# Layer-0 aggregation split over two PSUM banks, and the first remainder of the phase-0 three-way bf16 split moved from GpSimd to VectorE with ScalarE's slot reordered

A Trainium2 kernel in raw Bass, reviewed for correctness before it was run.

## The reference

~~~python
import numpy as np
import jax
import jax.numpy as jnp
def _softmax(x, axis=-1):
    return jax.nn.softmax(x, axis=axis)
def _gelu(x):
    return jax.nn.gelu(x, approximate=True)
def _silu(x):
    return jax.nn.silu(x)
def _sigmoid(x):
    return jax.nn.sigmoid(x)
def _layernorm(x, axis=-1, eps=1e-05):
    m = jnp.mean(x, axis=axis, keepdims=True)
    v = jnp.var(x, axis=axis, keepdims=True)
    return (x - m) / jnp.sqrt(v + eps)
def _scatter_add(tgt, idx, src, axis=0):
    return tgt.at[idx].add(src)
def _segment_sum(src, seg, n):
    return jax.ops.segment_sum(src, seg, n)
kernel_name = 'mk_gnn_ffn_d1_gnn_r8_8cf8da'
def setup_inputs(seed: int=0):
    np.random.seed(seed)
    _w = jnp.asarray
    def _rec_inputs():
        import jax
        import jax.numpy as jnp
        _gk = jax.random.key(seed)
        x = -0.0002117 + 1 * jax.random.normal(jax.random.fold_in(_gk, 1), (12500, 256), jnp.float32)
        src = jax.random.randint(jax.random.fold_in(_gk, 2), (200000,), 0, 12500, jnp.int32)
        dst = jnp.minimum((12500 * jax.random.uniform(jax.random.fold_in(_gk, 3), (200000,)) ** 2.0).astype(jnp.int32), 99999)
        _o = jnp.argsort(dst, stable=True)
        src = src[_o]
        dst = dst[_o]
        return (x, src, dst)
    x, src, dst = _rec_inputs()
    def _L0_gnn_setup():
        import jax, jax.numpy as jnp
        import numpy as np
        N_NODES = 12500
        N_EDGES = 200000
        D = 256
        def _sage_layer(x, src, dst, inv_deg, W_self, W_neigh, b):
            agg = jax.ops.segment_sum(x[src], dst, num_segments=N_NODES)
            mean = agg * inv_deg[:, None]
            return x @ W_self + mean @ W_neigh + b
        key = jax.random.key(seed)
        ks = jax.random.split(key, 16)
        inp = {'features': jax.random.normal(ks[0], (N_NODES, D), dtype=jnp.float32), 'src': jax.random.randint(ks[1], (N_EDGES,), 0, N_NODES, dtype=jnp.int32), 'dst': jax.random.randint(ks[2], (N_EDGES,), 0, N_NODES, dtype=jnp.int32)}
        scale = 1.0 / np.sqrt(D)
        for i in range(3):
            inp[f'W{i}_self'] = jax.random.normal(ks[3 + 4 * i], (D, D), dtype=jnp.float32) * scale
            inp[f'W{i}_neigh'] = jax.random.normal(ks[4 + 4 * i], (D, D), dtype=jnp.float32) * scale
            inp[f'b{i}'] = jnp.zeros((D,), dtype=jnp.float32)
        return inp
    _L0_gnn_all = _L0_gnn_setup()
    _L0_gnn_in = {k: v for k, v in _L0_gnn_all.items() if k in ('W0_self', 'W0_neigh', 'b0', 'W1_self', 'W1_neigh', 'b1', 'W2_self', 'W2_neigh', 'b2')}
    del _L0_gnn_all
    def _L0_ffn_setup():
        import jax, jax.numpy as jnp
        import numpy as np
        B, S, D = (8, 512, 256)
        H = 4 * D
        CAPACITY = 0.5
        key = jax.random.key(seed)
        ks = jax.random.split(key, 6)
        x = jax.random.normal(ks[0], (B, S, D), dtype=jnp.float32)
        attention_mask = jnp.zeros((B, 1, 1, S), dtype=jnp.float32)
        wr = jax.random.normal(ks[1], (D, 1), dtype=jnp.float32) * 0.02
        br = jnp.zeros((1,), dtype=jnp.float32)
        w1 = jax.random.normal(ks[2], (D, H), dtype=jnp.float32) * 0.02
        b1 = jnp.zeros((H,), dtype=jnp.float32)
        w2 = jax.random.normal(ks[3], (H, D), dtype=jnp.float32) * 0.02
        b2 = jnp.zeros((D,), dtype=jnp.float32)
        return {'x': x, 'attention_mask': attention_mask, 'wr': wr, 'br': br, 'w1': w1, 'b1': b1, 'w2': w2, 'b2': b2}
    _L0_ffn_all = _L0_ffn_setup()
    _L0_ffn_in = {k: v for k, v in _L0_ffn_all.items() if k in ('attention_mask', 'wr', 'br', 'w1', 'b1', 'w2', 'b2')}
    del _L0_ffn_all
    return {'x': x, 'src': src, 'dst': dst, 'L0_gnn_W0_self': _L0_gnn_in['W0_self'], 'L0_gnn_W0_neigh': _L0_gnn_in['W0_neigh'], 'L0_gnn_b0': _L0_gnn_in['b0'], 'L0_gnn_W1_self': _L0_gnn_in['W1_self'], 'L0_gnn_W1_neigh': _L0_gnn_in['W1_neigh'], 'L0_gnn_b1': _L0_gnn_in['b1'], 'L0_gnn_W2_self': _L0_gnn_in['W2_self'], 'L0_gnn_W2_neigh': _L0_gnn_in['W2_neigh'], 'L0_gnn_b2': _L0_gnn_in['b2'], 'L0_ffn_attention_mask': _L0_ffn_in['attention_mask'], 'L0_ffn_wr': _L0_ffn_in['wr'], 'L0_ffn_br': _L0_ffn_in['br'], 'L0_ffn_w1': _L0_ffn_in['w1'], 'L0_ffn_b1': _L0_ffn_in['b1'], 'L0_ffn_w2': _L0_ffn_in['w2'], 'L0_ffn_b2': _L0_ffn_in['b2']}
def reference(x, src, dst, L0_gnn_W0_self, L0_gnn_W0_neigh, L0_gnn_b0, L0_gnn_W1_self, L0_gnn_W1_neigh, L0_gnn_b1, L0_gnn_W2_self, L0_gnn_W2_neigh, L0_gnn_b2, L0_ffn_attention_mask, L0_ffn_wr, L0_ffn_br, L0_ffn_w1, L0_ffn_b1, L0_ffn_w2, L0_ffn_b2):
    import jax
    import jax.numpy as jnp
    def _L0_gnn_ref(features, src, dst, W0_self, W0_neigh, b0, W1_self, W1_neigh, b1, W2_self, W2_neigh, b2):
        import jax, jax.numpy as jnp
        import numpy as np
        N_NODES = 12500
        N_EDGES = 200000
        D = 256
        def _sage_layer(x, src, dst, inv_deg, W_self, W_neigh, b):
            agg = jax.ops.segment_sum(x[src], dst, num_segments=N_NODES)
            mean = agg * inv_deg[:, None]
            return x @ W_self + mean @ W_neigh + b
        deg = jax.ops.segment_sum(jnp.ones_like(src, dtype=features.dtype), dst, num_segments=N_NODES)
        inv_deg = 1.0 / jnp.maximum(deg, 1.0)
        h = _sage_layer(features, src, dst, inv_deg, W0_self, W0_neigh, b0)
        h = jax.nn.relu(h)
        h = _sage_layer(h, src, dst, inv_deg, W1_self, W1_neigh, b1)
        h = jax.nn.relu(h)
        h = _sage_layer(h, src, dst, inv_deg, W2_self, W2_neigh, b2)
        return h
    def _L0_ffn_ref(x, attention_mask, wr, br, w1, b1, w2, b2):
        import jax, jax.numpy as jnp
        import numpy as np
        B, S, D = (8, 512, 256)
        H = 4 * D
        CAPACITY = 0.5
        b, s, d = x.shape
        weights = (jnp.einsum('bsd,do->bso', x, wr) + br)[..., 0]
        k = max(1, int(CAPACITY * s))
        kk = k - 1 if k > 1 else 1
        _, idx = jax.lax.top_k(weights, k)
        sel_idx = idx[:, :kk]
        sel = jnp.take_along_axis(x, sel_idx[:, :, None], axis=1)
        h = jax.nn.gelu(jnp.einsum('bkd,dh->bkh', sel, w1) + b1)
        y = jnp.einsum('bkh,hd->bkd', h, w2) + b2
        w_sel = jnp.take_along_axis(weights, sel_idx, axis=1)
        y = y * w_sel[..., None]
        batch_idx = jnp.arange(b)[:, None]
        processed = jnp.zeros_like(x).at[batch_idx, sel_idx].set(y)
        return processed + x
    x = x + _L0_gnn_ref(_layernorm(x, axis=-1), src, dst, L0_gnn_W0_self, L0_gnn_W0_neigh, L0_gnn_b0, L0_gnn_W1_self, L0_gnn_W1_neigh, L0_gnn_b1, L0_gnn_W2_self, L0_gnn_W2_neigh, L0_gnn_b2)
    x = x + _L0_ffn_ref(_layernorm(x, axis=-1)[None], L0_ffn_attention_mask, L0_ffn_wr, L0_ffn_br, L0_ffn_w1, L0_ffn_b1, L0_ffn_w2, L0_ffn_b2)[0]
    return x
_drawn_inputs = setup_inputs
def setup_inputs(seed=0):
    import zlib
    import numpy as np
    out = dict(_drawn_inputs(seed))
    spreads = {'L0_gnn_b0': (0.0, 0.1),
     'L0_gnn_b1': (0.0, 0.1),
     'L0_gnn_b2': (0.0, 0.1),
     'L0_ffn_b1': (0.0, 0.8),
     'L0_ffn_b2': (0.0, 0.8)}
    factors = {'L0_ffn_wr': 3.464, 'L0_ffn_w1': 7.937, 'L0_ffn_w2': 7.428}
    for name, (base, spread) in spreads.items():
        noise = np.random.default_rng([zlib.crc32(name.encode()), seed]).standard_normal(out[name].shape)
        drawn = base * np.exp(spread * noise) if base else spread * noise
        out[name] = jnp.asarray(drawn.astype(out[name].dtype))
    for name, factor in factors.items():
        out[name] = (out[name] * factor).astype(out[name].dtype)
    return out
~~~

## The kernel before

This version passed the check below.

Parts that the change does not touch are left out, as marked.

~~~python
from contextlib import ExitStack
import numpy as np
import concourse.bass as bass
from concourse import mybir
ALU = mybir.AluOpType
ACT = mybir.ActivationFunctionType
AX = mybir.AxisListType
F32 = mybir.dt.float32
BF16 = mybir.dt.bfloat16
I32 = mybir.dt.int32
P = 128
PARTS = 3
GROUP = 4
RING = 32
RING_BLOCKS = RING // GROUP
LN_EPS = 1e-5
LAYERS = 3
PEEL = 6
LAST_LOOPED = 96
BATCH = 4
FIN_BUFS = 12
def gnn_ffn_program(nc, x, src, dst, w_self, w_neigh, b_gnn, wr, br, w1, b1, w2, b2, out):
    N, D = x.shape
    E = src.shape[0]
    H = w1.shape[1]
    KD, KH = D // P, H // P
    NT = -(-N // P)
    TAIL_ROWS = N - (NT - 1) * P
    TILES = -(-E // P)
    TAIL_EDGES = E - (TILES - 1) * P
    BLOCKS = -(-TILES // GROUP)
    TURN_TILES = RING
    HALF_TILES = TURN_TILES // 2
    HALF_BLOCKS = HALF_TILES // GROUP
    PADDED = -(-TILES // TURN_TILES) * TURN_TILES
    PADDED_BLOCKS = PADDED // GROUP
    TURNS_PER_LAYER = PADDED // TURN_TILES
    FULL_TURNS = BLOCKS // RING_BLOCKS
    LAST_BLOCKS = BLOCKS - FULL_TURNS * RING_BLOCKS
    PAIRS = BLOCKS + NT - 1
    CHUNKS = -(-PADDED // P)
    WHOLE = TILES // P
    SELECTED = max(1, N // 2) - 1
    DIGIT = 3
    TRIALS = 2 ** DIGIT - 1
    ROUNDS = (6, 6, 5)
    BATCHES = NT // BATCH + 1
    BLOCK_BITS = BLOCKS.bit_length()
    assert 3 * BLOCK_BITS < 31 and NT % 2 == 0
    assert NT == LAST_LOOPED + 2 and BATCHES % 4 == 1 and RING >= 4 * BATCH and PAIRS % RING_BLOCKS == 0 and FULL_TURNS == TURNS_PER_LAYER - 1
    FFN_ROUNDS = 6
# ... lines 52 to 56 left out
    table = [nc.dram_tensor(f"table{l}", (N, PARTS * D), BF16).ap() for l in range(LAYERS)]
    idx_dram = nc.dram_tensor("idx_dram", (P, PADDED + TURN_TILES), I32).ap()
    yw_dram = nc.dram_tensor("yw_dram", (N, D), F32).ap()
    with ExitStack() as ctx:
        def sb(name, shape, dt=F32):
            return ctx.enter_context(nc.sbuf_tensor(name, shape, dt))
        def psum(name, shape):
            return ctx.enter_context(nc.psum_tensor(name, shape, F32))
        def sem(name):
            return ctx.enter_context(nc.semaphore(name))
# ... lines 67 to 111 left out
        fin = [area[:, k * BATCH * D:(k + 1) * BATCH * D].rearrange("p (b d) -> p b d", d=D)
               for area, bufs in ((gath[:].rearrange("p r d -> p (r d)").bitcast(F32), FIN_BUFS),)
               for k in range(bufs)]
        assert len(fin) == FIN_BUFS
        part, trial, gains = (stats4[0][:].rearrange("p b s -> p (b s)")[:, k * TRIALS:(k + 1) * TRIALS]
                              for k in range(3))
        sel = inv_deg
        agg = [psum(f"agg{p}", [P, 512]) for p in range(2)]
        ids_ps = psum("ids_ps", [P, 512])
        window_ids = [ids_ps[:, p * P:(p + 1) * P] for p in range(2)]
        tp = psum("tp", [P, KD, 256])
        hid = psum("hid", [P, 2, 512])
        y0 = psum("y0", [P, 512])
        yb = [y0[:], hid[:, 0, :]]
        rest4 = [hidT[p][:].rearrange("p k n -> p (k n)").rearrange("p (b d) -> p b d", d=D) for p in range(2)]
        zT = [hidT[p][:, 0:2 * KD, :] for p in range(2)]
        totals_ps = agg[0][:, 0:TRIALS]
        hT = hid[:, 1, 0:KD * P].rearrange("p (k n) -> p k n", k=KD)
        FREE_WINDOWS = 48
        at = [FREE_WINDOWS * D]
        def scratch(cols, dt=F32):
            a = resid[:].rearrange("p n d -> p (n d)")[:, at[0]:at[0] + cols]
            at[0] += cols
            return a if dt == F32 else a.bitcast(dt)
        last_dst = scratch(BLOCKS, I32)
        last_win = scratch(BLOCKS, I32)
# ... lines 138 to 173 left out
        sd4_ready = sem("sd4_ready")
        rstd4_ready = sem("rstd4_ready")
        ln_ready = sem("ln_ready")
        hi4_ready = sem("hi4_ready")
        rest4_ready = sem("rest4_ready")
        mid4_ready = sem("mid4_ready")
        lo4_ready = sem("lo4_ready")
        shift4_ready = sem("shift4_ready")
        half_added = sem("half_added")
        slots_stored = [sem(f"slots_stored{k}") for k in range(4)]
        mean_ready = sem("mean_ready")
        ln_copied = sem("ln_copied")
        z_tp_ready = sem("z_tp_ready")
        zT_ready = sem("zT_ready")
        hT_ready = sem("hT_ready")
        x_loaded = [sem(f"x_loaded{p}") for p in range(2)]
        stats_ready = sem("stats_ready")
        mv_ready = sem("mv_ready")
        sd_ready = sem("sd_ready")
        rstd_ready = sem("rstd_ready")
        deg_ready = sem("deg_ready")
        inv_ready = sem("inv_ready")
        o_ready = sem("o_ready")
# ... lines 197 to 224 left out
        N_CONSTS = 10
        N_WEIGHTS = 16 * (2 * (LAYERS - 1) + LAYERS + 5)
# ... lines 227 to 238 left out
        def exists(n):
            return not isinstance(n, int) or 0 <= n < NT
        def earlier(half, p, delay):
            return half - (delay - p + 1) // 2
        def col(n):
            return bass.ds(n, 1) if not isinstance(n, int) else slice(n, n + 1)
        def window_rows(t, n):
# ... lines 246 to 256 left out
        TURNS = LAST_LOOPED // (FIN_BUFS * BATCH)
        def over_batches(eng, slot, first, last):
            if first == 0:
                for q in range(4):
# ... lines 261 to 266 left out
            if last > BATCHES // 4:
                for q in range(4):
                    slot(BATCHES // 4, q)
        def batch(turn, q, delay):
            b = turn * 4 + (q - delay)
            return None if isinstance(b, int) and not 0 <= b < BATCHES else b
        def batch_windows(b):
            n = b * BATCH
            return range(n, NT) if isinstance(b, int) and b == BATCHES - 1 else [n + i for i in range(BATCH)]
        def batch_turn(turn, q, delay, scale):
            return turn * scale + (scale if q >= delay else 0)
        def window_span(t, n):
# ... lines 279 to 281 left out
        def _(sp):
            def load_x(turn, q):
# ... lines 284 to 288 left out
                if isinstance(b, int) and b == BATCHES - 1:
                    sp.wait_ge(pad_ready, 1)
                    for k, n in enumerate(batch_windows(b)):
                        sp.wait_ge(x0_loaded[k], turn * 16)
                        sp.dma_start(resid[0:rows(n), n, :], window_rows(x, n)).then_inc(x0_loaded[k], 16)
                else:
                    sp.dma_start(resid[:, bass.ds(b * BATCH, BATCH), :], window_span(x, b * BATCH)
# ... lines 296 to 312 left out
            for l in range(LAYERS):
# ... lines 314 to 317 left out
                if l:
                    sp.dma_start(bias[:, l - 1, :], b_gnn[l].partition_broadcast(P)).then_inc(w_loaded, 16)
            sp.dma_start(w2_sb[:], w2.rearrange("(k p) n -> p k n", p=P)).then_inc(w_loaded, 16)
            sp.dma_start(b2_sb[:], b2.partition_broadcast(P)).then_inc(w_loaded, 16)
# ... lines 322 to 336 left out
            for layer in range(LAYERS):
                def relay_turn(it, blocks):
                    for h in range(2):
                        for q in range(h * HALF_BLOCKS, (h + 1) * HALF_BLOCKS):
                            if q < blocks:
                                turns = FULL_TURNS + (q < LAST_BLOCKS)
                                sp.wait_ge(landed[q], it * (16 * GROUP) + 16 * GROUP * (layer * turns + 1))
                            sp.sem_inc(rows_ready, 1)
                        sp.dma_start(idx_ring[:, h, :],
# ... lines 346 to 353 left out
            for p in range(2):
                sp.wait_ge(yw_stored[p], 16 * (FIN_BUFS * BATCH // 2))
            def load_batch(it, k):
                sp.dma_start(fin[k], window_span(yw_dram, it * (FIN_BUFS * BATCH) + k * BATCH)
# ... lines 358 to 370 left out
                sp.dma_start(fin[p][0:rows(n), 0, :], window_rows(yw_dram, n)).then_inc(fin_loaded[p], 16)
        @block.gpsimd
        def _(pool):
            g = nc.gpsimd
            small = dict(allow_small_or_imprecise_dtypes=True)
            g.iota(iota_row[:], [[1, P]], base=0, channel_multiplier=0, **small).then_inc(consts, 1)
            g.iota(iota_col[:], [[1, 1]], base=0, channel_multiplier=1, **small).then_inc(consts, 1)
            g.iota(window_base[:], [[P, NT]], base=0, channel_multiplier=0, **small).then_inc(consts, 1)
            g.iota(node_rev[:], [[-P, NT]], base=N, channel_multiplier=-1, **small).then_inc(consts, 1)
            def batch_tiles(b, q, delay):
                cols, k = len(batch_windows(b)), (q - delay) % 4
                return cols, resid[:, bass.ds(b * BATCH, cols), :], gath[:, k * BATCH:k * BATCH + cols, :]
            def first_rest(turn, q):
                b, p = batch(turn, q, 2), q % 2
                if b is None:
                    return
                cols, ln, parts = batch_tiles(b, q, 2)
                pool.wait_ge(hi4_ready, turn * 4 + (q - 1))
                if not isinstance(b, int) or b >= 2:
                    pool.wait_ge(lo4_ready, turn * 4 + (q - 3))
                g.tensor_tensor(rest4[p][:, 0:cols, :], ln, parts[:, :, 0:D], ALU.subtract).then_inc(rest4_ready, 1)
            def slot_phase0(turn, q):
                first_rest(turn, q)
            over_batches(pool, slot_phase0, 0, BATCHES)
            for layer in range(LAYERS):
                if layer:
                    for p in range(2):
                        pool.wait_ge(stored[p], 16 * (NT // 2) * layer)
                else:
                    for k in range(4):
                        pool.wait_ge(slots_stored[k], 16 * (1 + BATCHES // 4 + (k < 2)))
                def gather_turn(it, blocks):
                    for h in range(2):
                        pool.wait_ge(idx_loaded[h], it * 16 + 16 * (layer * TURNS_PER_LAYER + 1))
                        for q in range(h * HALF_BLOCKS, min((h + 1) * HALF_BLOCKS, blocks)):
                            pool.wait_ge(slots_free, it * RING_BLOCKS + (layer * PADDED_BLOCKS + q + 1))
                            pool.sem_inc(pool_turn, 1)
                            for j in range(q * GROUP, (q + 1) * GROUP):
# ... lines 409 to 416 left out
        def _(pe):
# ... lines 418 to 427 left out
            for c in range(CHUNKS):
                for h in range(2):
                    pe.wait_ge(edge_T_copied, c * 2 + (h + 1))
                    nc.tensor.transpose(yb[h][:, 0:P], edge_f[:, h, c, :], ident[:]).then_inc(edge_T, 1)
            pe.wait_ge(w_loaded, N_WEIGHTS)
            pe.wait_ge(edge_T_copied, CHUNKS * 2 + 2)
            def transposes(phase, n, p):
                pe.wait_ge(feat_ready, turned(phase, n))
                if phase == 2 and isinstance(n, int) and n == 0:
                    pe.wait_ge(zT_ready, NT)
                else:
                    pe.wait_ge(featT_ready, upto(phase, n - 1))
                r = rows(n)
                for k in range(KD):
                    last = nc.tensor.transpose(tp[:, k, 0:r], feat[p][0:r, k * P:(k + 1) * P], ident[0:r, 0:r])
                last.then_inc(tp_ready, 1)
            def layer_product(phase, n, p):
                pe.wait_ge(featT_ready, upto(phase, n))
                if phase > 1 or not isinstance(n, int) or n >= 2:
                    pe.wait_ge(lo_ready, upto(phase, n - 2))
                r = rows(n)
                for k in range(KD):
                    w = w_gnn[:, k, phase, :] if phase < 2 else w_gnn2[:, k, :]
                    last = mm(yb[p][0:r, :], featT[p][:, k, 0:r], w, start=(k == 0), stop=(k == KD - 1))
                last.then_inc(mm_ready, 1)
            def transposes_z(n, p):
                pe.wait_ge(mean_ready, n + 1)
                pe.wait_ge(ln_copied, n + 1)
                if not isinstance(n, int) or n:
                    pe.wait_ge(zT_ready, n)
                r = rows(n)
                for k in range(KD):
                    for h, z in enumerate((feat[p], xb[p])):
                        last = nc.tensor.transpose(tp[:, h, k * P:k * P + r], z[0:r, k * P:(k + 1) * P],
# ... lines 462 to 475 left out
            def aggregate(layer, n, half, p):
                first, shared = pe_blocks(half, p)
                if layer == 2 and (not isinstance(n, int) or n >= 2):
                    pe.wait_ge(o_ready, n - 1)
                elif layer == 2:
                    pe.wait_ge(feat_ready, turned(2, NT - 2 + n))
                elif layer == 1 and (not isinstance(n, int) or n >= 2):
                    pe.wait_ge(feat_ready, turned(2, n - 2))
                elif layer == 1:
                    pe.wait_ge(mean_ready, NT - 2 + n + 1)
                elif not isinstance(n, int) or n >= 2:
                    pe.wait_ge(mean_ready, n - 1)
                lo_cols = D + 1 if layer == 0 else D
                free = dict(stop=False, skip_group_check=True)
                ends = dict(stop=True, skip_group_check=True)
                mm(agg[p][:, 0:lo_cols], zeros[:], ones_bf[:, 0:lo_cols], start=True, **free)
                if layer:
                    mm(agg[p][:, D:2 * D], zeros[:], ones_bf[:, 0:D], start=True, **free)
                def block_products(b, last_block=False):
                    base = pe.snap((b % RING_BLOCKS) * GROUP)
                    pair = pe.snap(((b + n) % RING_BLOCKS) * GROUP)
                    pe.wait_ge(onehot_ready, b + n + (layer * PAIRS + 1))
                    pe.wait_ge(rows_ready, b + (layer * PADDED_BLOCKS + 1))
                    for j in range(GROUP):
                        oh = onehot[:, bass.ds(pair, GROUP), :][:, j:j + 1, :]
                        tile_rows = gath[:, bass.ds(base, GROUP), :][:, j:j + 1, :]
                        flags = ends if last_block and j == GROUP - 1 else free
                        if layer:
                            mm(agg[p][:, 0:2 * D], oh, tile_rows[:, :, 0:2 * D], start=False, **flags)
                            last = mm(agg[p][:, 0:D], oh, tile_rows[:, :, 2 * D:3 * D], start=False, **flags)
                            continue
                        for t in range(PARTS):
                            cols = lo_cols if t == PARTS - 1 else D
                            last = mm(agg[p][:, 0:cols], oh, tile_rows[:, :, t * D:t * D + cols], start=False,
                                      **(flags if t == PARTS - 1 else free))
                    return last
                with pe.If(first < shared):
                    with pe.Fori(first, shared) as b:
                        block_products(b).then_inc(slots_free, 1)
                block_products(shared, last_block=True).then_inc(agg_ready, 1)
                if isinstance(n, int) and n == NT - 1:
                    pe.wait_ge(rows_ready, (layer + 1) * PADDED_BLOCKS)
                    pe.wait_ge(agg_ready, (layer + 1) * NT)
                    pe.sem_inc(slots_free, PADDED_BLOCKS - BLOCKS + 1)
            pe.wait_ge(steps_ready, 1)
            def slot_layer0(w, half, p):
# ... lines 522 to 557 left out
            pe.wait_ge(w1_loaded, 16)
            pe.wait_ge(lo_ready, upto(2, NT - 1))
            def slot_ffn(w, half, p):
                if exists(w - 2):
# ... lines 562 to 569 left out
            def total(i):
                pe.wait_ge(part_ready, i + 1)
                mm(totals_ps, ones[:, 0:P], part, start=True, stop=True).then_inc(total_ready, 1)
            last = NT - 1
            total(0)
# ... lines 575 to 588 left out
        def _(dve):
            v = nc.vector
            v.memset(zeros[:], 0.0).then_inc(consts, 1)
            v.memset(ones[:], 1.0).then_inc(consts, 1)
            v.memset(eps[:], LN_EPS).then_inc(consts, 1)
            v.memset(gath[:, :, PARTS * D:PARTS * D + 2], 1.0).then_inc(consts, 1)
            v.memset(edge_i[:, 0, WHOLE:CHUNKS, :], 0).then_inc(consts, 1)
            v.memset(edge_i[:, 1, WHOLE:CHUNKS, :], N).then_inc(consts, 1)
# ... lines 597 to 614 left out
            def normalise4(turn, q):
                b, p = batch(turn, q, 1), 1 - q % 2
                if b is None:
                    return
                done = turn * 4 + q
                dve.wait_ge(sd4_ready, done)
                cols = len(batch_windows(b))
                if not isinstance(b, int) or b >= 2:
                    dve.wait_ge(ln_ready, turn * 4 + (q - 2))
                v.reciprocal(rstd4[p][:, 0:cols], sd4[p][:, 0:cols]).then_inc(rstd4_ready, 1)
                dve.wait_ge(rstd4_ready, done)
                v.scalar_tensor_tensor(out=shift4[p][:, 0:cols], in0=mv4[p][:, 0:cols, 0], scalar=-1.0,
                                       in1=rstd4[p][:, 0:cols], op0=ALU.mult, op1=ALU.mult
                                       ).then_inc(shift4_ready, 1)
            def last_part(turn, q):
                b, p = batch(turn, q, 3), 1 - q % 2
                if b is None:
                    return
                cols, k = len(batch_windows(b)), (q - 3) % 4
                parts = gath[:, k * BATCH:k * BATCH + cols, :]
                dve.wait_ge(mid4_ready, turn * 4 + (q - 2))
                v.tensor_tensor(parts[:, :, 2 * D:3 * D], rest4[p][:, 0:cols, :], parts[:, :, D:2 * D],
                                ALU.subtract).then_inc(lo4_ready, 1)
            def slot_phase0(turn, q):
                statistics(turn, q)
                normalise4(turn, q)
                last_part(turn, q)
            PREP_TURN = 1
            over_batches(dve, slot_phase0, 0, PREP_TURN)
            v.memset(win_block[0:1, 0, 0:1], 0).then_inc(prep, 1)
            dve.wait_ge(last_loaded, 16)
            v.tensor_scalar(last_win[0:1, 0:BLOCKS - 1], last_dst[0:1, 0:BLOCKS - 1], P.bit_length() - 1, None,
                            ALU.arith_shift_right).then_inc(prep, 1)
            dve.wait_ge(prep, 2)
            v.tensor_copy(last_winf[0:1, 0:BLOCKS - 1], last_win[0:1, 0:BLOCKS - 1]).then_inc(prep, 1)
            dve.wait_ge(bcast_ready, 1)
            v.tensor_scalar(before[:, 0:BLOCKS - 1], y0[:, 0:BLOCKS - 1], iota_col[:, 0:1], None,
                            ALU.is_le).then_inc(prep, 1)
            dve.wait_ge(prep, 4)
            v.tensor_reduce(win_cnt, before[:, 0:BLOCKS - 1], AX.X, ALU.add).then_inc(prep, 1)
            dve.wait_ge(ends_T, 1)
            v.tensor_copy(win_block[0:1, :, :].rearrange("p j t -> p (j t)")[:, 1:NT + 1], tp[0:1, 0, 0:NT]
# ... lines 657 to 660 left out
            dve.sem_inc(edge_T_copied, 2)
            def copy_chunk(c, at_c, cols):
                dve.wait_ge(edge_T, c * 2 + 1)
                v.tensor_copy(idx_all[:, bass.ds(at_c, cols)], yb[0][:, 0:cols]).then_inc(edge_T_copied, 1)
                dve.wait_ge(edge_T, c * 2 + 2)
                v.tensor_copy(dst_f[:, bass.ds(at_c, cols)], yb[1][:, 0:cols]).then_inc(edge_T_copied, 1)
            with dve.Fori(0, CHUNKS - 1) as c:
                copy_chunk(c, dve.snap(c * P), P)
# ... lines 669 to 684 left out
            dve.sem_inc(steps_ready, 1)
            v.memset(resid[:, LAST_LOOPED:NT, :], 0.0).then_inc(pad_ready, 1)
            dve.wait_ge(pad_ready, 1)
            over_batches(dve, slot_phase0, PREP_TURN, BATCHES)
            dve.wait_ge(w_loaded, N_WEIGHTS)
            dve.wait_ge(lo4_ready, BATCHES)
            def x_stats(phase, n, half, p, src_tile):
                v.bn_stats(stats[p][0:rows(n), :], src_tile).then_inc(stats_ready, 1)
# ... lines 693 to 695 left out
            def normalise(phase, n, p, src_tile):
# ... lines 697 to 701 left out
                dve.wait_ge(tp_ready, turned(phase, n - 2))
                v.tensor_scalar(feat[p][0:r, :], src_tile, mv[p][0:r, 0:1], rstd[p][0:r, 0:1],
                                ALU.subtract, ALU.mult).then_inc(feat_ready, 1)
            def split_product(phase, n, p):
                r = rows(n)
                dve.wait_ge(mm_ready, upto(phase, n))
                dve.wait_ge(hi_ready, upto(phase, n))
                if phase > 1 or not isinstance(n, int) or n:
                    dve.wait_ge(lo_ready, upto(phase, n - 1))
                v.tensor_tensor(rest[0:r, :], yb[p][0:r, 0:D], split[p][0:r, 0, :],
                                ALU.subtract).then_inc(rest_ready, 1)
                v.tensor_tensor(resid[0:r, col(n), :], yb[p][0:r, D:2 * D], bias[0:r, phase - 1, :],
                                ALU.add).then_inc(self_ready, 1)
                dve.wait_ge(mid_ready, upto(phase, n))
                v.tensor_tensor(split[p][0:r, 2, :], rest[0:r, :], split[p][0:r, 1, :],
                                ALU.subtract).then_inc(lo_ready, 1)
            dve_blocks = pair_blocks(dve)
            def onehots(layer, n, half, p):
                first, shared = dve_blocks(half, p)
                v.tensor_scalar(window_ids[p], iota_row[:], window_base[:, col(n)], None,
                                ALU.add).then_inc(ids_ready, 1)
                dve.wait_ge(ids_ready, n + (layer * NT + 1))
                dve.sem_inc(dve_turn, 1)
                def block_onehots(b):
                    pair, tiles = dve.snap(((b + n) % RING_BLOCKS) * GROUP), nc.s_assert_within(
                        dve.snap(b * GROUP), 0, (BLOCKS - 1) * GROUP,
                        skip_runtime_bounds_check_because="blocks are counted from the sorted edges, below BLOCKS")
                    dve.wait_ge(slots_free, b + (layer * PADDED_BLOCKS + 2))
                    v.tensor_tensor(onehot[:, bass.ds(pair, GROUP), :],
                                    window_ids[p].unsqueeze(1).to_broadcast([P, GROUP, P]),
                                    dst_f[:, bass.ds(tiles, GROUP)].unsqueeze(2).to_broadcast([P, GROUP, P]),
                                    ALU.is_equal).then_inc(onehot_ready, 1)
                with dve.Fori(first, shared + 1) as b:
                    block_onehots(b)
            def mean_done(n, p):
                r = rows(n)
                dve.wait_ge(agg_ready, n + 1)
                v.tensor_scalar(deg[0:r, :], agg[p][0:r, D:D + 1], 1.0, None, ALU.max).then_inc(deg_ready, 1)
                dve.wait_ge(deg_ready, n + 1)
                v.reciprocal(inv_deg[0:r, col(n)], deg[0:r, :]).then_inc(inv_ready, 1)
                dve.wait_ge(inv_ready, n + 1)
                if not isinstance(n, int) or n >= 2:
                    dve.wait_ge(z_tp_ready, n - 1)
                mean, inv = feat[p][0:r, :], inv_deg[0:r, col(n)]
                v.tensor_scalar(mean, agg[p][0:r, 0:D], inv, None, ALU.mult).then_inc(mean_ready, 1)
            def aggregate_done(layer, n, p):
                r = rows(n)
                dve.wait_ge(agg_ready, n + (layer * NT + 1))
                total, inv = resid[0:r, col(n), :], inv_deg[0:r, col(n)]
                v.scalar_tensor_tensor(out=total, in0=agg[p][0:r, D:2 * D], scalar=inv, in1=total,
                                       op0=ALU.mult, op1=ALU.add).then_inc(half_added, 1)
                dve.wait_ge(half_added, n + ((layer - 1) * NT + 1))
                o = feat[p] if layer < 2 else rest
                if layer == 1 and (not isinstance(n, int) or n >= 2):
                    dve.wait_ge(tp_ready, turned(2, n - 2))
                elif layer == 1:
                    dve.wait_ge(z_tp_ready, NT)
                v.scalar_tensor_tensor(out=o[0:r, :], in0=agg[p][0:r, 0:D], scalar=inv, in1=total,
                                       op0=ALU.mult, op1=ALU.add
                                       ).then_inc(feat_ready if layer < 2 else o_ready, 1)
            def slot_layer0(w, half, p):
                if exists(w):
# ... lines 764 to 778 left out
            dve.wait_ge(self_ready, NT * 2)
            dve.wait_ge(lo_ready, NT * 2)
            def ffn_result(n, half, p):
                r = rows(n)
                dve.wait_ge(y_ready, n + 1)
                if not isinstance(n, int) or n >= 2:
                    dve.wait_ge(yw_stored[p], half * 16)
                v.tensor_tensor(yw[p][0:r, :], y0[0:r, 0:D], b2_sb[0:r, :], ALU.add).then_inc(ysum_ready, 1)
                dve.wait_ge(weight_ready, n + 1)
                dve.wait_ge(ysum_ready, n + 1)
                v.tensor_scalar(yw[p][0:r, :], yw[p][0:r, :], weight[0:r, col(n)], None,
                                ALU.mult).then_inc(yw_ready, 1)
            def slot_ffn(w, half, p):
                if exists(w):
                    onehots(2, w, half, p)
                if exists(w - 1):
# ... lines 795 to 802 left out
                    dve.wait_ge(o_ready, n + 1)
                    v.tensor_tensor(x1[q][0:r, :], rest[0:r, :], xb[q][0:r, :], ALU.add).then_inc(x1_ready, 1)
                    dve.wait_ge(x1_ready, n + 1)
                    x_stats(3, n, half, q, x1[q][0:r, :])
                    normalise(3, n, q, x1[q][0:r, :])
                    dve.wait_ge(feat_ready, turned(3, n))
                    v.tensor_tensor(rest[0:r, :], feat[q][0:r, :], wr_sb[0:r, :], ALU.mult).then_inc(routed_ready, 1)
                    v.tensor_tensor(resid[0:r, col(n), :], x1[q][0:r, :], feat[q][0:r, :],
                                    ALU.add).then_inc(base_ready, 1)
                    dve.wait_ge(routed_ready, n + 1)
                    v.tensor_reduce(weight[0:r, col(n)], rest[0:r, :], AX.X, ALU.add).then_inc(route_ready, 1)
                    dve.wait_ge(route_ready, n + 1)
                    v.tensor_scalar(weight[0:r, col(n)], weight[0:r, col(n)], br_sb[0:r, 0:1], None,
                                    ALU.add).then_inc(weight_ready, 1)
                if exists(w - 4) and not (isinstance(w, int) and w == NT):
                    ffn_result(w - 4, earlier(half, p, 4), p)
# ... lines 819 to 849 left out
            def total_of(done):
                v.tensor_reduce(part[:, 0:1], flag, AX.X, ALU.add).then_inc(part_ready, 1)
                dve.wait_ge(total_ready, done + 1)
            def search(rounds, beside=None):
# ... lines 854 to 856 left out
                PER_ROUND = 6
                def one_round(i, base):
                    link(v.tensor_scalar(trial, iota_row[:, 1:TRIALS + 1], step, thr, ALU.mult, ALU.add), base)
                    link(v.tensor_tensor(flags, cand.unsqueeze(1).to_broadcast([P, TRIALS, NT]),
                                         trial.unsqueeze(2).to_broadcast([P, TRIALS, NT]), ALU.is_ge), base)
                    v.tensor_reduce(part, flags, AX.X, ALU.add).then_inc(part_ready, 1)
                    dve.wait_ge(total_ready, i + (done + 1))
                    link(v.tensor_scalar(gains, totals_ps, wanted, step, ALU.is_ge, ALU.mult), base)
# ... lines 865 to 912 left out
            for p, n in enumerate(range(LAST_LOOPED, NT)):
                r = rows(n)
                dve.wait_ge(fin_loaded[p], 16 * (TURNS + 1))
                v.scalar_tensor_tensor(out=fin[p][0:r, 0, :], in0=fin[p][0:r, 0, :], scalar=sel[0:r, n:n + 1],
                                       in1=resid[0:r, n, :], op0=ALU.mult, op1=ALU.add).then_inc(fin_ready, 1)
        @block.scalar
        def _(act):
            a = nc.scalar
            act.wait_ge(consts, N_CONSTS)
            def std_dev(phase, n, p):
                r = rows(n)
                act.wait_ge(mv_ready, n + 1)
                a.activation(sd[p][0:r, :], mv[p][0:r, 1:2], ACT.Sqrt, bias=eps[0:r, 0:1]).then_inc(sd_ready, 1)
            def copy_transposed(phase, n, p):
                r = rows(n)
                act.wait_ge(tp_ready, turned(phase, n))
                if phase == 3 and (not isinstance(n, int) or n >= 2):
                    act.wait_ge(y_ready, n - 1)
                elif phase == 3:
                    act.wait_ge(mm_ready, NT * 2)
                else:
                    act.wait_ge(mm_ready, upto(phase, n - 2))
                func = ACT.Relu if phase == 2 else ACT.Copy
                a.activation(featT[p][:, :, 0:r], tp[:, :, 0:r], func).then_inc(featT_ready, 1)
            def split_store(phase, n, half, p):
                r = rows(n)
                act.wait_ge(mm_ready, upto(phase, n))
                if phase > 1 or not isinstance(n, int) or n >= 2:
                    act.wait_ge(stored[p], half * 16 + 16 * (phase - 1) * (NT // 2))
                a.copy(split[p][0:r, 0, :], yb[p][0:r, 0:D]).then_inc(hi_ready, 1)
                act.wait_ge(rest_ready, upto(phase, n))
                a.copy(split[p][0:r, 1, :], rest[0:r, :]).then_inc(mid_ready, 1)
                act.wait_ge(mid_ready, upto(phase, n))
                act.wait_ge(lo_ready, upto(phase, n))
                act.dma_start(window_rows(table[phase], n),
                              split[p][0:r, :, :].rearrange("p t d -> p (t d)")).then_inc(stored[p], 16)
            def slot_phase0(turn, q):
                b, p = batch(turn, q, 0), q % 2
                if b is not None:
                    cols = len(batch_windows(b))
                    act.wait_ge(mv4_ready, turn * 4 + (q + 1))
                    a.activation(sd4[p][:, 0:cols], mv4[p][:, 0:cols, 1], ACT.Sqrt, bias=eps[:, 0:1]
                                 ).then_inc(sd4_ready, 1)
                b = batch(turn, q, 2)
                if b is not None:
                    cols, k = len(batch_windows(b)), (q - 2) % 4
                    act.wait_ge(rest4_ready, turn * 4 + (q - 1))
                    a.copy(gath[:, k * BATCH:k * BATCH + cols, D:2 * D], rest4[p][:, 0:cols, :]
                           ).then_inc(mid4_ready, 1)
                b = batch(turn, q, 1)
                if b is not None:
                    cols, k, p = len(batch_windows(b)), (q - 1) % 4, 1 - q % 2
                    act.wait_ge(shift4_ready, turn * 4 + q)
                    for i, n in enumerate(batch_windows(b)):
                        z = resid[:, col(n), :]
                        ins = a.activation(z, z, ACT.Identity, bias=shift4[p][:, i:i + 1], scale=rstd4[p][:, i:i + 1])
                    ins.then_inc(ln_ready, 1)
                    act.wait_ge(ln_ready, turn * 4 + q)
                    act.wait_ge(slots_stored[k], batch_turn(turn, q, 1, 16))
                    act.sem_inc(act_turn, 1)
                    a.copy(gath[:, k * BATCH:k * BATCH + cols, 0:D], resid[:, bass.ds(b * BATCH, cols), :]
                           ).then_inc(hi4_ready, 1)
                b = batch(turn, q, 3)
                if b is not None:
                    k = (q - 3) % 4
                    act.wait_ge(mid4_ready, turn * 4 + (q - 2))
                    act.wait_ge(lo4_ready, turn * 4 + (q - 2))
                    if isinstance(b, int) and b == BATCHES - 1:
                        for i, n in enumerate(batch_windows(b)):
                            act.dma_start(window_rows(table[0], n), gath[0:rows(n), k * BATCH + i, 0:PARTS * D]
                                          ).then_inc(slots_stored[i], 16)
                    else:
                        act.dma_start(window_span(table[0], b * BATCH), gath[:, k * BATCH:(k + 1) * BATCH, 0:PARTS * D]
                                      ).then_inc(slots_stored[k], 16)
            for k in range(4):
# ... lines 988 to 1063 left out
def kernel(x, src, dst, L0_gnn_W0_self, L0_gnn_W0_neigh, L0_gnn_b0, L0_gnn_W1_self, L0_gnn_W1_neigh, L0_gnn_b1,
# ... lines 1065 to 1070 left out
    def give(name, a):
        a = np.ascontiguousarray(a)
        arrays[name] = a
        return nc.dram_tensor(name, a.shape, mybir.dt.from_np(a.dtype), kind="ExternalInput").ap()
    out = nc.dram_tensor("out", x.shape, F32, kind="ExternalOutput").ap()
# ... lines 1076 to 1085 left out
~~~

## The change

The change makes layer 0 aggregate the way layers 1 and 2 do: one 512-column matmul adds the hi and mid parts, and a second adds the lo part plus the degree column in a bank of its own. VectorE then joins the three sums into the mean. One-column start matmuls replace the wide zero fills, and phase 1 keeps its products in `y0` because `hid[:, 0, :]` now holds a lo sum. In phase 0 the first remainder moves from GpSimd to VectorE, and ScalarE issues the hi copy before the mid copy so that VectorE gets its input sooner.

~~~diff
--- before.py
+++ after.py
@@ -121,9 +121,13 @@
         window_ids = [ids_ps[:, p * P:(p + 1) * P] for p in range(2)]
         tp = psum("tp", [P, KD, 256])
         hid = psum("hid", [P, 2, 512])
         y0 = psum("y0", [P, 512])
+        lo0 = psum("lo0", [P, 512])
+        agg_lo = [lo0[:], hid[:, 0, :]]
         yb = [y0[:], hid[:, 0, :]]
+        def product_ps(phase, p):
+            return y0[:] if phase == 1 else yb[p]
         rest4 = [hidT[p][:].rearrange("p k n -> p (k n)").rearrange("p (b d) -> p b d", d=D) for p in range(2)]
         zT = [hidT[p][:, 0:2 * KD, :] for p in range(2)]
         totals_ps = agg[0][:, 0:TRIALS]
         hT = hid[:, 1, 0:KD * P].rearrange("p (k n) -> p k n", k=KD)
@@ -179,8 +183,10 @@
         mid4_ready = sem("mid4_ready")
         lo4_ready = sem("lo4_ready")
         shift4_ready = sem("shift4_ready")
         half_added = sem("half_added")
+        lo_added = sem("lo_added")
+        mid_added = sem("mid_added")
         slots_stored = [sem(f"slots_stored{k}") for k in range(4)]
         mean_ready = sem("mean_ready")
         ln_copied = sem("ln_copied")
         z_tp_ready = sem("z_tp_ready")
@@ -376,23 +382,8 @@
             g.iota(iota_row[:], [[1, P]], base=0, channel_multiplier=0, **small).then_inc(consts, 1)
             g.iota(iota_col[:], [[1, 1]], base=0, channel_multiplier=1, **small).then_inc(consts, 1)
             g.iota(window_base[:], [[P, NT]], base=0, channel_multiplier=0, **small).then_inc(consts, 1)
             g.iota(node_rev[:], [[-P, NT]], base=N, channel_multiplier=-1, **small).then_inc(consts, 1)
-            def batch_tiles(b, q, delay):
-                cols, k = len(batch_windows(b)), (q - delay) % 4
-                return cols, resid[:, bass.ds(b * BATCH, cols), :], gath[:, k * BATCH:k * BATCH + cols, :]
-            def first_rest(turn, q):
-                b, p = batch(turn, q, 2), q % 2
-                if b is None:
-                    return
-                cols, ln, parts = batch_tiles(b, q, 2)
-                pool.wait_ge(hi4_ready, turn * 4 + (q - 1))
-                if not isinstance(b, int) or b >= 2:
-                    pool.wait_ge(lo4_ready, turn * 4 + (q - 3))
-                g.tensor_tensor(rest4[p][:, 0:cols, :], ln, parts[:, :, 0:D], ALU.subtract).then_inc(rest4_ready, 1)
-            def slot_phase0(turn, q):
-                first_rest(turn, q)
-            over_batches(pool, slot_phase0, 0, BATCHES)
             for layer in range(LAYERS):
                 if layer:
                     for p in range(2):
                         pool.wait_ge(stored[p], 16 * (NT // 2) * layer)
@@ -442,14 +433,16 @@
                     last = nc.tensor.transpose(tp[:, k, 0:r], feat[p][0:r, k * P:(k + 1) * P], ident[0:r, 0:r])
                 last.then_inc(tp_ready, 1)
             def layer_product(phase, n, p):
                 pe.wait_ge(featT_ready, upto(phase, n))
-                if phase > 1 or not isinstance(n, int) or n >= 2:
+                if phase == 1 and (not isinstance(n, int) or n):
+                    pe.wait_ge(lo_ready, n)
+                elif phase > 1:
                     pe.wait_ge(lo_ready, upto(phase, n - 2))
                 r = rows(n)
                 for k in range(KD):
                     w = w_gnn[:, k, phase, :] if phase < 2 else w_gnn2[:, k, :]
-                    last = mm(yb[p][0:r, :], featT[p][:, k, 0:r], w, start=(k == 0), stop=(k == KD - 1))
+                    last = mm(product_ps(phase, p)[0:r, :], featT[p][:, k, 0:r], w, start=(k == 0), stop=(k == KD - 1))
                 last.then_inc(mm_ready, 1)
             def transposes_z(n, p):
                 pe.wait_ge(mean_ready, n + 1)
                 pe.wait_ge(ln_copied, n + 1)
@@ -487,11 +480,11 @@
                     pe.wait_ge(mean_ready, n - 1)
                 lo_cols = D + 1 if layer == 0 else D
                 free = dict(stop=False, skip_group_check=True)
                 ends = dict(stop=True, skip_group_check=True)
-                mm(agg[p][:, 0:lo_cols], zeros[:], ones_bf[:, 0:lo_cols], start=True, **free)
-                if layer:
-                    mm(agg[p][:, D:2 * D], zeros[:], ones_bf[:, 0:D], start=True, **free)
+                mm(agg[p][:, 0:1], zeros[:], ones_bf[:, 0:1], start=True, **free)
+                if layer == 0:
+                    mm(agg_lo[p][:, 0:1], zeros[:], ones_bf[:, 0:1], start=True, **free)
                 def block_products(b, last_block=False):
                     base = pe.snap((b % RING_BLOCKS) * GROUP)
                     pair = pe.snap(((b + n) % RING_BLOCKS) * GROUP)
                     pe.wait_ge(onehot_ready, b + n + (layer * PAIRS + 1))
@@ -499,16 +492,11 @@
                     for j in range(GROUP):
                         oh = onehot[:, bass.ds(pair, GROUP), :][:, j:j + 1, :]
                         tile_rows = gath[:, bass.ds(base, GROUP), :][:, j:j + 1, :]
                         flags = ends if last_block and j == GROUP - 1 else free
-                        if layer:
-                            mm(agg[p][:, 0:2 * D], oh, tile_rows[:, :, 0:2 * D], start=False, **flags)
-                            last = mm(agg[p][:, 0:D], oh, tile_rows[:, :, 2 * D:3 * D], start=False, **flags)
-                            continue
-                        for t in range(PARTS):
-                            cols = lo_cols if t == PARTS - 1 else D
-                            last = mm(agg[p][:, 0:cols], oh, tile_rows[:, :, t * D:t * D + cols], start=False,
-                                      **(flags if t == PARTS - 1 else free))
+                        mm(agg[p][:, 0:2 * D], oh, tile_rows[:, :, 0:2 * D], start=False, **flags)
+                        low = agg[p][:, 0:D] if layer else agg_lo[p][:, 0:lo_cols]
+                        last = mm(low, oh, tile_rows[:, :, 2 * D:2 * D + lo_cols], start=False, **flags)
                     return last
                 with pe.If(first < shared):
                     with pe.Fori(first, shared) as b:
                         block_products(b).then_inc(slots_free, 1)
@@ -625,21 +613,33 @@
                 dve.wait_ge(rstd4_ready, done)
                 v.scalar_tensor_tensor(out=shift4[p][:, 0:cols], in0=mv4[p][:, 0:cols, 0], scalar=-1.0,
                                        in1=rstd4[p][:, 0:cols], op0=ALU.mult, op1=ALU.mult
                                        ).then_inc(shift4_ready, 1)
+            def batch_parts(b, q, delay):
+                cols, k = len(batch_windows(b)), (q - delay) % 4
+                return cols, gath[:, k * BATCH:k * BATCH + cols, :]
+            def first_rest(turn, q):
+                b, p = batch(turn, q, 2), q % 2
+                if b is None:
+                    return
+                cols, parts = batch_parts(b, q, 2)
+                dve.wait_ge(hi4_ready, turn * 4 + (q - 1))
+                dve.sem_inc(dve_turn, 1)
+                v.tensor_tensor(rest4[p][:, 0:cols, :], resid[:, bass.ds(b * BATCH, cols), :], parts[:, :, 0:D],
+                                ALU.subtract).then_inc(rest4_ready, 1)
             def last_part(turn, q):
                 b, p = batch(turn, q, 3), 1 - q % 2
                 if b is None:
                     return
-                cols, k = len(batch_windows(b)), (q - 3) % 4
-                parts = gath[:, k * BATCH:k * BATCH + cols, :]
+                cols, parts = batch_parts(b, q, 3)
                 dve.wait_ge(mid4_ready, turn * 4 + (q - 2))
                 v.tensor_tensor(parts[:, :, 2 * D:3 * D], rest4[p][:, 0:cols, :], parts[:, :, D:2 * D],
                                 ALU.subtract).then_inc(lo4_ready, 1)
             def slot_phase0(turn, q):
                 statistics(turn, q)
                 normalise4(turn, q)
                 last_part(turn, q)
+                first_rest(turn, q)
             PREP_TURN = 1
             over_batches(dve, slot_phase0, 0, PREP_TURN)
             v.memset(win_block[0:1, 0, 0:1], 0).then_inc(prep, 1)
             dve.wait_ge(last_loaded, 16)
@@ -707,11 +707,12 @@
                 dve.wait_ge(mm_ready, upto(phase, n))
                 dve.wait_ge(hi_ready, upto(phase, n))
                 if phase > 1 or not isinstance(n, int) or n:
                     dve.wait_ge(lo_ready, upto(phase, n - 1))
-                v.tensor_tensor(rest[0:r, :], yb[p][0:r, 0:D], split[p][0:r, 0, :],
+                y = product_ps(phase, p)
+                v.tensor_tensor(rest[0:r, :], y[0:r, 0:D], split[p][0:r, 0, :],
                                 ALU.subtract).then_inc(rest_ready, 1)
-                v.tensor_tensor(resid[0:r, col(n), :], yb[p][0:r, D:2 * D], bias[0:r, phase - 1, :],
+                v.tensor_tensor(resid[0:r, col(n), :], y[0:r, D:2 * D], bias[0:r, phase - 1, :],
                                 ALU.add).then_inc(self_ready, 1)
                 dve.wait_ge(mid_ready, upto(phase, n))
                 v.tensor_tensor(split[p][0:r, 2, :], rest[0:r, :], split[p][0:r, 1, :],
                                 ALU.subtract).then_inc(lo_ready, 1)
@@ -735,16 +736,22 @@
                     block_onehots(b)
             def mean_done(n, p):
                 r = rows(n)
                 dve.wait_ge(agg_ready, n + 1)
-                v.tensor_scalar(deg[0:r, :], agg[p][0:r, D:D + 1], 1.0, None, ALU.max).then_inc(deg_ready, 1)
+                v.tensor_scalar(deg[0:r, :], agg_lo[p][0:r, D:D + 1], 1.0, None, ALU.max).then_inc(deg_ready, 1)
                 dve.wait_ge(deg_ready, n + 1)
                 v.reciprocal(inv_deg[0:r, col(n)], deg[0:r, :]).then_inc(inv_ready, 1)
                 dve.wait_ge(inv_ready, n + 1)
                 if not isinstance(n, int) or n >= 2:
                     dve.wait_ge(z_tp_ready, n - 1)
                 mean, inv = feat[p][0:r, :], inv_deg[0:r, col(n)]
-                v.tensor_scalar(mean, agg[p][0:r, 0:D], inv, None, ALU.mult).then_inc(mean_ready, 1)
+                v.tensor_scalar(mean, agg_lo[p][0:r, 0:D], inv, None, ALU.mult).then_inc(lo_added, 1)
+                dve.wait_ge(lo_added, n + 1)
+                v.scalar_tensor_tensor(out=mean, in0=agg[p][0:r, D:2 * D], scalar=inv, in1=mean, op0=ALU.mult,
+                                       op1=ALU.add).then_inc(mid_added, 1)
+                dve.wait_ge(mid_added, n + 1)
+                v.scalar_tensor_tensor(out=mean, in0=agg[p][0:r, 0:D], scalar=inv, in1=mean, op0=ALU.mult,
+                                       op1=ALU.add).then_inc(mean_ready, 1)
             def aggregate_done(layer, n, p):
                 r = rows(n)
                 dve.wait_ge(agg_ready, n + (layer * NT + 1))
                 total, inv = resid[0:r, col(n), :], inv_deg[0:r, col(n)]
@@ -938,9 +945,9 @@
                 r = rows(n)
                 act.wait_ge(mm_ready, upto(phase, n))
                 if phase > 1 or not isinstance(n, int) or n >= 2:
                     act.wait_ge(stored[p], half * 16 + 16 * (phase - 1) * (NT // 2))
-                a.copy(split[p][0:r, 0, :], yb[p][0:r, 0:D]).then_inc(hi_ready, 1)
+                a.copy(split[p][0:r, 0, :], product_ps(phase, p)[0:r, 0:D]).then_inc(hi_ready, 1)
                 act.wait_ge(rest_ready, upto(phase, n))
                 a.copy(split[p][0:r, 1, :], rest[0:r, :]).then_inc(mid_ready, 1)
                 act.wait_ge(mid_ready, upto(phase, n))
                 act.wait_ge(lo_ready, upto(phase, n))
@@ -952,14 +959,8 @@
                     cols = len(batch_windows(b))
                     act.wait_ge(mv4_ready, turn * 4 + (q + 1))
                     a.activation(sd4[p][:, 0:cols], mv4[p][:, 0:cols, 1], ACT.Sqrt, bias=eps[:, 0:1]
                                  ).then_inc(sd4_ready, 1)
-                b = batch(turn, q, 2)
-                if b is not None:
-                    cols, k = len(batch_windows(b)), (q - 2) % 4
-                    act.wait_ge(rest4_ready, turn * 4 + (q - 1))
-                    a.copy(gath[:, k * BATCH:k * BATCH + cols, D:2 * D], rest4[p][:, 0:cols, :]
-                           ).then_inc(mid4_ready, 1)
                 b = batch(turn, q, 1)
                 if b is not None:
                     cols, k, p = len(batch_windows(b)), (q - 1) % 4, 1 - q % 2
                     act.wait_ge(shift4_ready, turn * 4 + q)
@@ -971,8 +972,14 @@
                     act.wait_ge(slots_stored[k], batch_turn(turn, q, 1, 16))
                     act.sem_inc(act_turn, 1)
                     a.copy(gath[:, k * BATCH:k * BATCH + cols, 0:D], resid[:, bass.ds(b * BATCH, cols), :]
                            ).then_inc(hi4_ready, 1)
+                b = batch(turn, q, 2)
+                if b is not None:
+                    cols, k = len(batch_windows(b)), (q - 2) % 4
+                    act.wait_ge(rest4_ready, turn * 4 + (q - 1))
+                    a.copy(gath[:, k * BATCH:k * BATCH + cols, D:2 * D], rest4[p][:, 0:cols, :]
+                           ).then_inc(mid4_ready, 1)
                 b = batch(turn, q, 3)
                 if b is not None:
                     k = (q - 3) % 4
                     act.wait_ge(mid4_ready, turn * 4 + (q - 2))
~~~

## The check

The check is the build for the chip, then a run in the instruction-level simulator with its race detector on. The run must end, and the outputs must be finite and agree with the reference within bounds. The ways it can end:

A. it passes
B. a data race: two accesses to the same memory (SBUF, PSUM or DRAM) that nothing orders, a PSUM bank conflict among them
C. a semaphore race: a wait that different increments can meet, or an increment or clear that is not ordered with a wait and can change what the wait sees
D. deadlock or hang: instructions wait on each other for ever, whether the build finds the cycle, the simulator stops, or the run times out
E. NaN or inf turns up in an output or on the way
F. wrong values: finite, but they differ from the reference by more than the check allows
G. a read of memory that was never written or still holds another tile's data, or an access out of bounds
H. the build refuses the kernel: no space, an operand or instruction that the hardware rules do not allow, or a check of the builder such as low-precision accumulation
I. the chip stops the program with an error

## The review, before the run

**PSUM space.** `agg` takes 2 banks, `ids_ps` 1, `tp` 1, `hid` 2, `y0` 1 and `lo0` 1. That is 8 of 8, so it fits if the omitted lines declare no other PSUM tensor.

**`agg` and `agg_lo`.**
- PE reuses them after `pe.wait_ge(mean_ready, n - 1)`. `mean_ready` now sits on the last of the three reads, and VectorE runs in order.
- The in-place chain on `mean` waits on `lo_added` and `mid_added` at n+1, one increment per window.
- Each VectorE op has a single PSUM input.
- `hid[:, 0, :]` and `hid[:, 1, :]` are separate banks, so `hT` does not collide with `agg_lo[1]`.

**One-column start.** `mm(agg[p][:, 0:1], ..., start=True)` relies on the start flag clearing the written-bits of the whole 2 KiB bank in all four quadrants. The Trainium skill's PSUM page states exactly that. The last block always runs and covers every column that is read later.

**`y0` in phase 1.** PE waits `lo_ready >= n`, so window n-1 is fully read; the ACT read is covered through `hi_ready`. Phase 2 window 0 waits only for `lo_ready` up to NT-2. Its inputs still need the layer-1 gathers, which wait for every phase-1 store, including window 97. The tighter wait could hang only under an unusual slot order in the omitted lines.

**Phase-0 counts.** Let s = turn*4+q.
- VectorE's `first_rest` handles batch s-2 and waits `hi4_ready >= s-1`, which ACT reaches in slot s-1.
- ACT's mid copy waits `rest4_ready >= s-1`, which VectorE gives in slot s.
- `last_part` for batch s-3 waits `mid4_ready >= s-2`, which ACT gives in slot s-1. There is no cycle.
- Dropping the `lo4_ready` wait is safe. `last_part` in the same slot waits on a mid copy that itself follows the previous `first_rest`, so earlier readers of `rest4` are done.
- `slots_stored` still orders the gathers behind every phase-0 access to `gath`.

**`rest4` parity in ACT's `slot_phase0` (least trusted).** The function starts with `b, p = batch(turn, q, 0), q % 2`. The delay-2 mid copy used that `p`, which matches VectorE's `first_rest` (`q % 2`).

The copy now stands after the delay-1 block. That block rebinds the name: `cols, k, p = len(batch_windows(b)), (q - 1) % 4, 1 - q % 2`. The moved block sets only `cols, k`, so `rest4[p][:, 0:cols, :]` now reads the other buffer whenever the delay-1 batch exists.

With numbers:
1. Turn 0, q=2: VectorE writes `rest4[0]` for batch 0.
2. ACT runs delay 1 for batch 1 and sets p=1. It waits `rest4_ready >= 1` and copies `rest4[1]` into the mid columns of batch 0.
3. `rest4[1]` is first written by `first_rest` at q=3. That follows `last_part`'s wait on this very mid copy, so the read always comes first.
4. `rest4[1]` is `hidT[1]`. Its visible uses (`zT`, then the FFN) come later, so the bytes were never written and hold NaN in the simulator.

The semaphores order this read against every write of the buffer, so it is not a race. Later batches copy the previous batch's remainder. There `lo = rest - mid` would mostly compensate, at reduced precision.

Batch 0 has no such rescue. Its mid is NaN, and lo = rest - NaN is NaN. `table[0]` rows 0 to 511 therefore carry NaN, and a one-hot matmul spreads it, because 0 times NaN is NaN. The cause is a read of unwritten SBUF; it should show as NaN from the first mid copy on. Finite wrong values would need `hidT[1]` to have been written in the omitted lines.

**Other checks.** The column slice `2*D:2*D + lo_cols` ends at 3D+1, inside the ones columns. `dve_turn` has no waiter in the shown code.

Chances: A 4%, B 4%, C 1%, D 3%, E 50%, F 5%, G 31%, H 2%, I 0%.

Forecast: E

## The result

The version read memory that it had not written, or went out of bounds.

~~~text
RuntimeError: Attempt to read data for sbuf tensor hidT1 (id: 39) accessed memory that's uninitialized
~~~

## The repair

A later version passed the same check. Against the failing version:

~~~diff
--- before.py
+++ after.py
@@ -969,19 +969,19 @@
                         ins = a.activation(z, z, ACT.Identity, bias=shift4[p][:, i:i + 1], scale=rstd4[p][:, i:i + 1])
                     ins.then_inc(ln_ready, 1)
                     act.wait_ge(ln_ready, turn * 4 + q)
                     act.wait_ge(slots_stored[k], batch_turn(turn, q, 1, 16))
                     act.sem_inc(act_turn, 1)
                     a.copy(gath[:, k * BATCH:k * BATCH + cols, 0:D], resid[:, bass.ds(b * BATCH, cols), :]
                            ).then_inc(hi4_ready, 1)
                 b = batch(turn, q, 2)
                 if b is not None:
-                    cols, k = len(batch_windows(b)), (q - 2) % 4
+                    cols, k, p = len(batch_windows(b)), (q - 2) % 4, q % 2
                     act.wait_ge(rest4_ready, turn * 4 + (q - 1))
                     a.copy(gath[:, k * BATCH:k * BATCH + cols, D:2 * D], rest4[p][:, 0:cols, :]
                            ).then_inc(mid4_ready, 1)
                 b = batch(turn, q, 3)
                 if b is not None:
                     k = (q - 3) % 4
                     act.wait_ge(mid4_ready, turn * 4 + (q - 2))
                     act.wait_ge(lo4_ready, turn * 4 + (q - 2))
                     if isinstance(b, int) and b == BATCHES - 1:
~~~

## Why

The fault is a name rebound between its definition and its use in ScalarE's `slot_phase0`. The function opens with `b, p = batch(turn, q, 0), q % 2`. The delay-1 block later sets `cols, k, p = len(batch_windows(b)), (q - 1) % 4, 1 - q % 2`.

Before the change the delay-2 block stood between those two lines, so `rest4[p]` was read with `p = q % 2`. The change moved the block below the delay-1 block. There it sets `b` and `cols, k = len(batch_windows(b)), (q - 2) % 4` but not `p`, and inherits `p = 1 - q % 2` whenever the delay-1 block ran. VectorE's `first_rest` writes the same batch under `b, p = batch(turn, q, 2), q % 2`, so writer and reader use opposite buffers.

The first trip, counted out:

1. At turn 0, q = 2, VectorE's `first_rest` has b = 0 and p = 0. It writes `rest4[0]`, a view of `hidT[0]`, and raises `rest4_ready` to 1.
2. In the same slot ScalarE's delay-1 block has b = 1, so it runs and leaves p = 1.
3. The delay-2 block has b = 0. It waits for `rest4_ready` at 0 * 4 + (2 - 1) = 1, which step 1 meets.
4. The copy then reads `rest4[1][:, 0:4, :]`, a view of `hidT[1]`. The message names this tensor as `hidT1`.

The first `first_rest` write to `rest4[1]` comes at q = 3. It stands after `last_part` in VectorE's order. `last_part` there waits for `mid4_ready` at 3 - 2 = 1, which only the copy of step 4 raises. The read therefore precedes the write on every schedule. The wait counts are all met, and the semaphores order a read of the wrong buffer.

With 25 batches the delay-1 block runs beside every delay-2 copy except that of batch 24 (turn 6, q = 2), where its own batch number is 25 and p stays `q % 2`. Batches 1 to 23 would read the previous batch's remainder. No run reached them.

The repair changes one line to `cols, k, p = len(batch_windows(b)), (q - 2) % 4, q % 2`. The copy again reads the buffer that `first_rest` of the same slot filled. This cures the fault rather than silencing the check: nothing is pre-filled, and the data read is now the batch's own remainder.

The repaired version passed with nothing else altered. The new order of the hi and mid copies, the move of the remainder to VectorE, the dropped `lo4_ready` wait, `lo0` and `agg_lo`, the one-column start matmuls and the single `y0` product buffer are therefore not the cause, and all of them stand in a version that passes.

The message names a tensor but no instruction or address. That the copy of batch 0 made the read rests on the trace above and on the one-line repair. Whether the wrong pairing in batches 1 to 23 alone would have exceeded the bounds is not settled (not run).

## On a chip

By the code, the fault would do harm on a chip as well (not run): batch 0's mid part would be made from whatever bytes `hidT[1]` held, and batches 1 to 23 from the previous batch's remainder. Since `lo` is computed as the remainder minus that mid part, finite leftovers of similar size would mostly cost precision, while large or NaN leftovers would ruin rows 0 to 511 of `table[0]`. Nothing shown says whether the chip would report the read.

## The review in hindsight

The review found the cause exactly and chose another letter. The deciding step was reading the moved block against the names it inherits: "The moved block sets only `cols, k`, so `rest4[p][:, 0:cols, :]` now reads the other buffer". It then counted turn 0, q = 2 and showed that the read comes before the first write of `rest4[1]` on every order. The message names that tensor.

The slip is in the last inference: "The cause is a read of unwritten SBUF; it should show as NaN from the first mid copy on." This assumes that the read is carried out and that its result is what gets noticed. The run stopped at the read itself.

The review's own sequence held the answer. The read of never-written bytes precedes any NaN in `gath`, in `table[0]` or in a matmul, and the list of endings names such a read as an ending of its own. Having proved that the bytes had no earlier writer among the visible lines, it had shown G directly, and E was only a consequence. The 31% on G shows the alternative was seen but ranked second.

## What to carry to other kernels

When a block moves within a function, list every name it reads without setting, and check which assignment now reaches it; a parity or slot index reused under one short name is the likely victim. Compare the index on the writing engine with the index on the reading engine for one concrete trip, since semaphore counts can all be met while the two use opposite buffers. A first trip that reads the wrong half of a double buffer can hit bytes never written, and the checker may stop at that read before any wrong value travels on.
